# A change to a kernel

A Trainium2 kernel in raw Bass. Each change is traced through the code before it is run; then its result is given, and at the end why.

## The inputs

The reference program's inputs, by name, type and shape:

~~~text
x: float32 [6250, 128]
src: int32 [206250]
dst: int32 [206250]
L0_gnn_W1: float32 [128, 128]
L0_gnn_b1: float32 [128]
L0_gnn_W2: float32 [256, 128]
L0_gnn_b2: float32 [128]
L0_gnn_W3: float32 [128, 128]
L0_gnn_b3: float32 [128]
L1_gnn_we_dst: float32 [128]
L1_gnn_we_src: float32 [128]
L1_gnn_be: float32 []
L1_gnn_w_proj: float32 [128, 128]
L1_gnn_b_proj: float32 [128]
L1_gnn_w1: float32 [256, 128]
L1_gnn_b1: float32 [128]
L1_gnn_w2: float32 [128, 128]
L1_gnn_b2: float32 [128]
L1_gnn_gamma: float32 [128]
L1_gnn_beta: float32 [128]
~~~

## The kernel

This version passes the check below. Parts that the changes do not touch are left out, as marked.

~~~python
import concourse.bass as bass
from concourse import mybir
from contextlib import ExitStack
N = 6250
E = 206250
F = 128
T = 128
TILES = -(-E // T)
PASS = 52
PASSES = TILES // PASS
GT = 4
GROUPS = PASS // GT
# ... lines 13 to 16 left out
ROWS = 124
COLS = TILES // ROWS
CH = 512
CHUNKS = N // CH
SB = CH // 128
STEPS = CHUNKS + 1
BLOCKS = SB * STEPS
NP = BLOCKS * 128
LP, LR = divmod(N - CHUNKS * CH, SB)
EVEN, ODD = (STEPS + 1) // 2, STEPS // 2
RP = 125
TAB = 132
# ... lines 29 to 34 stand in the diff
def build(nc, x, src, dst, W1, b1, W2, b2, W3, b3, we_dst, we_src, be, w_proj, b_proj,
          w1, bb1, w2, bb2, gamma, beta, out):
    fp32, bf16, i32 = mybir.dt.float32, mybir.dt.bfloat16, mybir.dt.int32
    ALU, ACT = mybir.AluOpType, mybir.ActivationFunctionType
    ds = bass.ds
    nc.disable_value_cache = True
    p_tab = nc.dram_tensor("p_tab", (NP, F), fp32, kind="Internal").ap()
    q_tab = nc.dram_tensor("q_tab", (NP, F), fp32, kind="Internal").ap()
    x1_tab = nc.dram_tensor("x1_tab", (NP, TAB), fp32, kind="Internal").ap()
    meta = nc.dram_tensor("meta", (4, TILES * T), bf16, kind="Internal").ap()
# ... lines 45 to 47 left out
    cont_d = nc.dram_tensor("cont_d", (1, TILES), fp32, kind="Internal").ap()
    ctx = ExitStack()
    with ctx:
        def sb(name, shape, dt=fp32):
            return ctx.enter_context(nc.sbuf_tensor(name, shape, dt))
        def sem(name):
            return ctx.enter_context(nc.semaphore(name))
        iota_2 = sb("iota_2", [128, 128, 2])
        iota_w = iota_2[:, :, 0]
        ident, iota_n, ones = sb("ident", [128, 128]), sb("iota_n", [128, 128]), sb("ones", [128, 128])
        W1s, W2s, Wpq, W3s = sb("W1s", [128, 128]), sb("W2s", [128, 2, 128]), sb("Wpq", [128, 2, 128]), sb("W3s", [128, 128])
        wprojs, w1s, w2s = sb("wprojs", [128, 128]), sb("w1s", [128, 2, 128]), sb("w2s", [128, 128])
        brow = sb("brow", [128, 2, 128])
        wsrc_row = sb("wsrc_row", [128, 128])
        wproj0 = sb("wproj0", [128, 128])
        cols = sb("cols", [128, 9])
        B1, B3, BB1, BB2, GAM, BET, WDST, BE, neg_p = (cols[:, i:i + 1] for i in range(9))
        srcT, relT, endT = sb("srcT", [128, TILES], i32), sb("relT", [128, TILES]), sb("endT", [128, TILES])
        rows = sb("rows", [128, TILES])
        cont = rows[0:1, :]
        base = rows[64:65, :].bitcast(i32)
        X = sb("X", [128, BLOCKS, TAB])
# ... lines 70 to 78 left out
        def z(shape, dt=fp32):
            n = 1
            for s in shape:
                n *= s
            words = n if dt != bf16 else n // 2
            assert top[0] + words <= ZW
            part = Z[:, top[0]:top[0] + words]
            top[0] += words
            assert top[0] <= ZW, top[0]
            if dt != fp32:
                part = part.bitcast(dt)
            if len(shape) == 2:
                part = part.rearrange("p (a b) -> p a b", a=shape[0])
            if len(shape) == 3:
                part = part.rearrange("p (a b c) -> p a b c", a=shape[0], b=shape[1])
            return part
        D = z([COLS, T + 2], i32)
# ... lines 96 to 105 stand in the diff
        SQ = [z([CH], bf16) for _ in range(3)]
        OH = [z([CH]) for _ in range(3)]
        M1 = [z([CH]) for _ in range(3)]
        S = [z([CH]) for _ in range(3)]
        STs = [z([CH]) for _ in range(3)]
        EOH = [z([GT, 128]) for _ in range(3)]
# ... lines 112 to 121 left out
        z3 = [z([T]) for _ in range(2)]
        lres = z([SC])
        EW = [z([128]) for _ in range(4)]
        LW = z([2, 128])
        mts = [z([3, T], bf16) for _ in range(2)]
        fw, bk, mM, low, lg = (z([T]) for _ in range(5))
        dif, exd = z([T + 1]), z([T + 1])
        top[0] = z2
# ... lines 130 to 135 stand in the diff
        lprod = [lrows[p][:, SB:2 * SB, :] for p in range(2)]
        run = sb("run", [128, 2, SC + 1])
        sel = sb("sel", [128, SC])
# ... lines 139 to 149 stand in the diff
        bc_in = [sem(f"bc_in{i}") for i in range(2)]
        dist_ok, oh_ok, x_mm, relu_ok, v_mm, scan_ok, s_tr, st_ok, eoh_ok, o_mm, acc_ok = (sem(n) for n in (
            "dist_ok", "oh_ok", "x_mm", "relu_ok", "v_mm", "scan_ok", "s_tr", "st_ok", "eoh_ok", "o_mm", "acc_ok"))
        n1_st, n1_tr, n1_add, n1_bn, stat_ok, sq_ok = (sem(n) for n in ("n1_st", "n1_tr", "n1_add", "n1_bn", "stat_ok", "sq_ok"))
        sc1_ok, nm_ok, lp_ok, ls_ok, cp_ok, n1_t2, x1t_ok, ld_mm, ldb_ok, tab_out = (sem(n) for n in (
            "sc1_ok", "nm_ok", "lp_ok", "ls_ok", "cp_ok", "n1_t2", "x1t_ok", "ld_mm", "ldb_ok", "tab_out"))
        cleared = sem("cleared")
        lw_hi, lw_mid, z3_ok = sem("lw_hi"), sem("lw_mid"), sem("z3_ok")
        meta_in = [sem(f"meta_in{i}") for i in range(2)]
        rows_landed = [sem(f"rows_landed{i}") for i in range(2)]
        ld_put, lw_tr, lw_ok, near_in, lw_in = [sem(f"ld_put{i}") for i in range(2)], sem("lw_tr"), sem("lw_ok"), [sem(f"near_in{i}") for i in range(2)], [sem(f"lw_in{i}") for i in range(2)]
        sq2_a, oh2_ok, z_ld, z_mm, low_ok, lg_ok, sc_ok, last_tr, run_ok, run_tr, cr, dif_ok, exp_ok, ev_tr, ev_ok = (sem(n) for n in (
            "sq2_a", "oh2_ok", "z_ld", "z_mm", "low_ok", "lg_ok", "sc_ok", "last_tr", "run_ok", "run_tr", "cr", "dif_ok", "exp_ok", "ev_tr", "ev_ok"))
        ew_ok, t_mm, sum_ok = sem("ew_ok"), sem("t_mm"), sem("sum_ok")
        y_ok, c_mm, mm_ok, ex_ok, ctx_ok, h1_mm, h1_ok, h2_mm, h2_ok, bn_ok = (sem(n) for n in (
# ... lines 165 to 169 left out
        turns = {e: sem(f"turns_{e}") for e in ("pool", "act", "dve", "dve_waits", "pe", "sp")}
        def after(eng, s, n):
            if not isinstance(n, int) or n > 0:
                eng.wait_ge(s, n)
        def settle(eng, name):
            eng.sem_inc(turns[name], 1)
        def over(eng, full, stages, width=None, tail=None):
            lag = max(k for k, _ in stages)
            first = 4
            def step(h, p, static):
                for k, f in stages:
                    if static and not 0 <= h - k <= full:
                        continue
                    f(h - k, (p - k) % 2, tail if static and h - k == full else width)
            for h in range(first):
                step(h, h % 2, True)
            assert lag <= first and full % 2 == 0
            with eng.Fori(first // 2, full // 2) as i:
                step(i * 2, 0, False)
# ... lines 189 to 203 stand in the diff
            return X[:, ds(h * SB + b, 1), 0:F].rearrange("p a b -> p (a b)")
        def in_order(a):
# ... lines 206 to 250 stand in the diff
                after(sp, x_mm, k - GROUPS + 1)
                for j in range(GT):
                    sp.dma_start(Pwin[:, g * GT + j, :], p_tab[ds(at[j], 128), :]).then_inc(win_in[g], 16)
            def spread(i, half):
                a, b = ((0, 7), (7, GROUPS))[half]
                after(sp, scan_ok, (i - 1) * GROUPS + b)
                for k in range(2):
                    sp.dma_start(bc[:, k, a * CH:b * CH],
                                 meta[k:k + 1, ds(i * (PASS * T) + a * CH, (b - a) * CH)].broadcast_to([128, (b - a) * CH])).then_inc(bc_in[half], 16)
            for k in range(K0):
                i, g = divmod(k, GROUPS)
# ... lines 262 to 267 stand in the diff
                settle(sp, "sp")
                sp.dma_start(x1_tab[ds(h * CH, CH), :].rearrange("(p b) f -> p b f", b=SB), X[:, ds(h * SB, SB), :]).then_inc(tab_out, 16)
            def store_ld(h, p, w):
                sp.wait_ge(ldb_ok, h + 1)
                settle(sp, "sp")
                sp.dma_start(ld_d[:, ds(h * CH, CH)], lrow[p]).then_inc(ld_put[p], 16)
            over(sp, CHUNKS, [(0, store_tab), (1, store_ld)])
            sp.wait_ge(ld_put[0], 16 * EVEN)
            sp.wait_ge(ld_put[1], 16 * ODD)
            def load_group(q, s):
                after(sp, lw_tr, q - 1)
                for c in range(2):
                    at = bases(mybir.EngineType.SP, q * SC + c * HC, HC)
                    for j in range(HC):
                        sp.dma_start(LW[c * HC + j:c * HC + j + 1, s, :], ld_d[0:1, ds(at[j], 128)]).then_inc(lw_in[s], 16)
# ... lines 283 to 296 left out
            def store_out(h, p, w):
                sp.wait_ge(nm2_ok, h + 1)
                settle(sp, "sp")
                if w:
                    sp.dma_start(out[CHUNKS * CH:N - LR, :].rearrange("(p b) f -> p b f", b=SB), outs[p][0:LP]).then_inc(out_done[p], 16)
                    sp.dma_start(out[N - LR:N, :].rearrange("(p b) f -> p b f", b=LR), outs[p][LP:LP + 1, 0:LR, :]).then_inc(out_done[p], 16)
                else:
                    sp.dma_start(out[ds(h * CH, CH), :].rearrange("(p b) f -> p b f", b=SB), outs[p]).then_inc(out_done[p], 16)
            over(sp, CHUNKS, [(0, store_out)], tail=1)
            sp.wait_ge(out_done[0], 16 * (EVEN + 1))
# ... lines 307 to 318 stand in the diff
            nc.gpsimd.memset(ones[:, :], 1.0).then_inc(consts, 1)
# ... lines 320 to 351 stand in the diff
                g = k % GROUPS
                after(pool, x_mm, k - GROUPS + 1)
                for j in range(GT):
                    gather(G[:, g * GT + j, 0:F], q_tab[:, :], k * GT + j).then_inc(landed[g], 16)
            pool.wait_ge(acc_ok, TILES)
            nc.gpsimd.memset(cacc, 0.0).then_inc(cleared, 1)
            nc.gpsimd.memset(LWd, 0.0).then_inc(cleared, 1)
            def src_product(h, p, w):
                pool.wait_ge(nm_ok, h + 1)
                settle(pool, "pool")
# ... lines 362 to 368 stand in the diff
            pool.wait_ge(tab_out, 16 * STEPS)
            for q in range(PASSES * 2):
                for j in range(SC):
                    if j % HC == 0:
                        after(pool, t_mm, (q - 2) * SC + j + HC)
                    gather(G[:, q % 2 * SC + j, :], x1_tab[:, :], q * SC + j).then_inc(rows_landed[q % 2], 16)
# ... lines 375 to 410 stand in the diff
                nc.scalar.activation(SQ[k % 3], bc[:, 0, g * CH:(g + 1) * CH], ACT.Square, bias=neg_p).then_inc(dist_ok, 1)
            def one_hot(k, g):
                act.wait_ge(dist_ok, k + 1)
                nc.scalar.activation(OH[k % 3], SQ[k % 3], ACT.Relu, bias=ones[:, 0:1], scale=-1.0).then_inc(oh_ok, 1)
# ... lines 415 to 419 left out
            def evac(k, g):
# ... lines 421 to 423 left out
                nc.scalar.copy(STs[k % 3], bank[4 + k % 2][:, :]).then_inc(st_ok, 1)
# ... lines 425 to 496 left out
            def relu1(c, p, w):
                act.wait_ge(h1_mm, c + 1)
                after(act, h2_mm, c - 1)
                nc.scalar.activation(h1[p][:, 0:w], bank[2 + p][:, 0:w], ACT.Relu, bias=BB1).then_inc(h1_ok, 1)
            def relu2(c, p, w):
                act.wait_ge(h2_mm, c + 1)
                settle(act, "act")
                nc.scalar.activation(H[:, ds(c * CH, w)], bank[4 + p][:, 0:w], ACT.Relu, bias=BB2).then_inc(h2_ok, 1)
            over(act, CHUNKS, [(0, spread_inv), (1, expo), (2, relu1), (3, relu2)], width=CH, tail=N - CHUNKS * CH)
            act.wait_ge(aff_ok, 2)
            nc.scalar.activation(scl[:, :], bnmv[:, 1:2], ACT.Sqrt, bias=eps[:, :]).then_inc(aff_ok, 1)
            act.wait_ge(aff_ok, 7)
            def affine(h, p, w):
                after(act, n2_tr, h - 1)
                settle(act, "act")
                nc.scalar.activation(by_block(stg[p][:, :]), in_order(H[:, ds(h * CH, CH)]), ACT.Identity, bias=shf[:, :], scale=scl[:, :]).then_inc(n2_st, 1)
            over(act, CHUNKS, [(0, affine)])
            act.wait_ge(stat2_ok, 1)
# ... lines 515 to 537 stand in the diff
                for c in range(COLS):
                    u = n * 4 + c // 4
                    if c % 4 == 0:
# ... lines 541 to 554 stand in the diff
                pe.wait_ge(win_in[g], i * 64 + 64)
                pe.wait_ge(oh_ok, k + 1)
                for j in range(GT):
                    o = bank[k % 2][:, j * 128:(j + 1) * 128]
                    nc.tensor.matmul(o, G[:, g * GT + j, 0:F], ident[:, :], start=True, stop=False)
                    last = nc.tensor.matmul(o, Pwin[:, g * GT + j, :], OH[k % 3][:, j * 128:(j + 1) * 128], start=False, stop=True)
                last.then_inc(x_mm, 1)
            def mm3(k, g):
                after(pe, scan_ok, k - 1)
                pe.wait_ge(relu_ok, k + 1)
                nc.tensor.matmul(bank[2 + k % 2][:, :], W3s[:, :], M1[k % 3], start=True, stop=True).then_inc(v_mm, 1)
            def tr_s(k, g):
# ... lines 567 to 569 left out
                for j in range(GT):
                    last = nc.tensor.transpose(bank[4 + k % 2][:, j * 128:(j + 1) * 128], S[k % 3][:, j * 128:(j + 1) * 128], ident[:, :])
                last.then_inc(s_tr, 1)
            def pick(k, g):
# ... lines 574 to 576 left out
                for j in range(GT):
                    last = nc.tensor.matmul(bank[6 + k % 2][:, j * 128:(j + 1) * 128], STs[k % 3][:, j * 128:(j + 1) * 128],
# ... lines 579 to 581 left out
            def tr_1(h, p, w):
                pe.wait_ge(n1_st, h + 1)
                after(pe, n1_add, h - 1)
                for b in range(SB):
                    last = nc.tensor.transpose(bank[p][:, b * 128:(b + 1) * 128], stg[p][:, b * 128:(b + 1) * 128], ident[:, :])
                last.then_inc(n1_tr, 1)
            over(pe, CHUNKS, [(0, tr_1)])
            def tr_2(h, p, w):
                pe.wait_ge(nm_ok, h + 1)
                after(pe, x1t_ok, h - 1)
                for b in range(SB):
                    last = nc.tensor.transpose(bank[2 + p][:, b * 128:(b + 1) * 128], nrm[p][:, b, :], ident[:, :])
# ... lines 594 to 660 left out
            def mm_c(c, p, w):
                after(pe, y_ok, c - 1)
                after(pe, rec_ok, c - 1)
                nc.tensor.matmul(bank[p][:, 0:w], wprojs[:, :], cacc[:, ds(c * CH, w)], start=True, stop=True)
                nc.tensor.matmul(bank[6 + p][:, 0:w], ones[0:1, :], inv[:, ds(c * CH, w)], start=True, stop=True).then_inc(c_mm, 1)
            def mm_h1(c, p, w):
                pe.wait_ge(ctx_ok, c + 1)
                after(pe, h1_ok, c - 1)
                nc.tensor.matmul(bank[2 + p][:, 0:w], w1s[:, 0, :], ctxb[p][:, 0:w], start=True, stop=False)
                nc.tensor.matmul(bank[2 + p][:, 0:w], w1s[:, 1, :], accT[:, ds(c * CH, w)], start=False, stop=True).then_inc(h1_mm, 1)
            def mm_h2(c, p, w):
                pe.wait_ge(h1_ok, c + 1)
# ... lines 673 to 678 stand in the diff
                pe.wait_ge(n2_st, h + 1)
                after(pe, n2_add, h - 1)
                for b in range(SB):
                    last = nc.tensor.transpose(bank[p][:, b * 128:(b + 1) * 128], stg[p][:, b * 128:(b + 1) * 128], ident[:, :])
                last.then_inc(n2_tr, 1)
            over(pe, CHUNKS, [(0, tr_3)])
        @block.vector
        def _(dve):
            v = nc.vector
            done = [0]
            def chain(ins):
                done[0] += 1
# ... lines 691 to 715 stand in the diff
            chain(v.tensor_scalar(contS[R, :], rel[R, :, T - 1:T].rearrange("p c e -> p (c e)"), 0.0, None, ALU.not_equal))
# ... lines 717 to 730 stand in the diff
                dve.wait_ge(v_mm, k + 1)
                v.tensor_tensor_scan(out=S[k % 3], data0=bc[:, 1, g * CH:(g + 1) * CH], data1=bank[2 + k % 2][:, :],
                                     initial=NEG if k == 0 else S[(k - 1) % 3][:, CH - 1:CH], op0=ALU.add, op1=ALU.max).then_inc(scan_ok, 1)
            def ends(*tiles):
                def f(k, g):
                    for j in tiles:
                        made = v.tensor_scalar(EOH[k % 3][:, j, :], iota_w, endT[:, k * GT + j:k * GT + j + 1], None, ALU.is_equal)
                    if j == GT - 1:
                        made.then_inc(eoh_ok, 1)
                return f
            def add_up(j):
                def f(k, g):
                    if j == 0:
                        at[0] = bases(mybir.EngineType.DVE, k * GT, GT)
                        dve.wait_ge(o_mm, k + 1)
                    win = accT[:, ds(at[0][j], 128)]
                    after(dve, acc_ok, k * GT + j)
                    v.tensor_tensor(win, win, bank[6 + k % 2][:, j * 128:(j + 1) * 128], ALU.add).then_inc(acc_ok, 1)
# ... lines 749 to 751 left out
                def f(h, p, w):
                    dve.wait_ge(sem_tr, h + 1)
                    xs = step_of(h)
                    v.tensor_tensor(xs, xs, bank[p][:, :].rearrange("p (b f) -> p b f", b=SB), ALU.add).then_inc(sem_add, 1)
                return f
            def row_stats(sem_add, sem_bn):
                def f(h, p, w):
                    dve.wait_ge(sem_add, h + 1)
                    settle(dve, "dve_waits")
                    for b in range(SB):
                        v.bn_stats(stats[:, ds(h * SB + b, 1), :].rearrange("p a b -> p (a b)"), block_of(h, b)).then_inc(sem_bn, 1)
                return f
            def moments(sem_bn, ready):
                dve.wait_ge(sem_bn, BLOCKS)
                me, ve, mo, vo = (stats[:, :, k] for k in (1, 2, 4, 5))
                chain(v.tensor_tensor(tmp[:, :], me, mo, ALU.subtract))
                chain(v.tensor_tensor(mean[:, :], me, mo, ALU.add))
                chain(v.tensor_tensor(var[:, :], ve, vo, ALU.add))
                chain(v.tensor_tensor(tmp[:, :], tmp[:, :], tmp[:, :], ALU.mult))
                chain(v.tensor_scalar(mean[:, :], mean[:, :], 0.5, None, ALU.mult))
                chain(v.tensor_scalar(tmp[:, :], tmp[:, :], 0.25, None, ALU.mult))
                v.scalar_tensor_tensor(out=var[:, :], in0=var[:, :], scalar=1.0 / F, in1=tmp[:, :], op0=ALU.mult, op1=ALU.add).then_inc(ready, 1)
            def scales(sq):
# ... lines 775 to 781 stand in the diff
            def scale_step(done, scaled):
                def f(h, p, w):
                    after(dve, done, h - 1)
                    v.tensor_tensor(stg[p][:, :].rearrange("p (b f) -> p b f", b=SB), step_of(h),
                                    rstd[:, ds(h * SB, SB)].unsqueeze(2).broadcast_to([128, SB, F]), ALU.mult).then_inc(scaled, 1)
                return f
            def shifted(p, h, to):
                return v.tensor_tensor(to, stg[p][:, :].rearrange("p (b f) -> p b f", b=SB),
# ... lines 790 to 830 left out
            def split_windows(q, s):
                dve.wait_ge(lw_hi, q + 1)
                after(dve, lw_ok, q)
                v.tensor_tensor(lres, bank[7][:, 64:64 + SC], part(s, 0), ALU.subtract).then_inc(lw_mid, 1)
# ... lines 835 to 837 left out
                v.tensor_tensor(part(s, 2), lres, part(s, 1), ALU.subtract).then_inc(lw_ok, 1)
            def weigh(t, s, j):
# ... lines 840 to 842 left out
                v.tensor_scalar(EW[t % 4], iota_w, relT[:, t:t + 1], evr[:, s, 0, j:j + 1], ALU.is_equal, ALU.mult).then_inc(ew_ok, 1)
            def sum_up(t, s, j, at):
                win = cacc[:, ds(at, 128)]
                if j + 4 > SC:
                    after(dve, sum_ok, t)
                dve.wait_ge(t_mm, t + 1)
# ... lines 849 to 854 stand in the diff
            for q in range(2 * PASSES):
                s = q % 2
                softmax(q, s)
# ... lines 858 to 868 left out
            def ratio(c, p, w):
# ... lines 870 to 872 left out
                v.tensor_tensor(Y[p][:, 0:w], bank[p][:, 0:w], rec[p][:, 0:w], ALU.mult).then_inc(y_ok, 1)
# ... lines 874 to 878 left out
            def elu(c, p, w):
                dve.wait_ge(ex_ok, c + 1)
                dve.wait_ge(mm_ok, c + 1)
                after(dve, h1_mm, c - 1)
                v.scalar_tensor_tensor(out=ctxb[p][:, 0:w], in0=ex[p][:, 0:w], scalar=-1.0, in1=mx[p][:, 0:w], op0=ALU.add, op1=ALU.add).then_inc(ctx_ok, 1)
            def col_stats(c, p, w):
# ... lines 885 to 890 stand in the diff
            dve.wait_ge(bn_ok, CHUNKS + 1)
            v.bn_aggr(bnmv[:, :], bnst[:, :, :].rearrange("p a b -> p (a b)")).then_inc(aff_ok, 2)
            dve.wait_ge(aff_ok, 3)
            v.reciprocal(scl[:, :], scl[:, :]).then_inc(aff_ok, 1)
            dve.wait_ge(aff_ok, 4)
            v.tensor_tensor(scl[:, :], scl[:, :], GAM, ALU.mult).then_inc(aff_ok, 1)
            dve.wait_ge(aff_ok, 5)
            v.scalar_tensor_tensor(out=shf[:, :], in0=bnmv[:, 0:1], scalar=-1.0, in1=scl[:, :], op0=ALU.mult, op1=ALU.mult).then_inc(aff_ok, 1)
            dve.wait_ge(aff_ok, 6)
            v.tensor_tensor(shf[:, :], shf[:, :], BET, ALU.add).then_inc(aff_ok, 1)
# ... lines 901 to 926 left out
~~~

## The check

Each version is built for the chip and then run in the instruction-level simulator with its race detector on. The run must end, and the outputs must be finite and agree with the reference within bounds. A version can fail by a data race, a semaphore race, a deadlock, NaN or inf, wrong values, a read of memory that it has not written, or a refusal by the build. The simulator fills memory that was never written with NaN and refuses most reads of bytes that still belong to an earlier tile.

## Change 1, to the kernel above

~~~diff
--- before.py
+++ after.py
@@ -29,6 +29,7 @@
 EPS = 1e-5
 SLOPE = 0.01
 NEG = -1.0e38
+X_TURNS = ((0, 1), (2, 4), (6, 8, 10), (3, 5, 7), (9, 11, 12))
 K0 = PASSES * GROUPS
 assert TILES == PASS * PASSES == ROWS * COLS and PASS == GT * GROUPS
 assert CHUNKS % 2 == 0 and LP > 0 and LR > 0 and N % RP == 0
@@ -96,10 +97,9 @@
         S0 = z([COLS, T], i32)
         srcF, rel, relend, flag = z([COLS, T]), z([COLS, T]), z([COLS, T]), z([COLS, T])
         metaS = z([4, COLS, T], bf16)
-        contS = z([COLS])
         xTs = [z([CH]) for _ in range(2)]
-        hTs = [z([CH]) for _ in range(2)]
-        pqs = [z([SB, 256]) for _ in range(2)]
+        pqs = [z([SB, 256]) for _ in range(4)]
+        W1T, Wf = z([128]), z([256])
         top[0] = 0
         Pwin = z([PASS, 128])
         bc = z([2, PASS * T], bf16)
@@ -130,6 +130,7 @@
         rec, Y, mn, mx, ex, ctxb, h1 = ([z([CH]) for _ in range(2)] for _ in range(7))
         outs = [z([SB, 128]) for _ in range(2)]
         inv = z([N])[0:1, :]
+        contS = sb("contS", [128, COLS])
         dens = sb("dens", [128, N // RP])
         stg = [sb(f"stg{i}", [128, CH]) for i in range(2)]
         lrow = [lrows[p].rearrange("p a b -> p (a b)")[0:1, 0:CH] for p in range(2)]
@@ -139,11 +140,13 @@
         carry = sb("carry", [128, 1])
         evr = sb("evr", [128, 2, 2, SC])
         bank = [ctx.enter_context(nc.psum_tensor(f"bank{i}", [128, 512], fp32)) for i in range(8)]
-        weights_in, x_in, lists_in, base_in, rows_in = (sem(n) for n in ("weights_in", "x_in", "lists_in", "base_in", "rows_in"))
-        consts, pads, prep = sem("consts"), sem("pads"), sem("prep")
-        x_st = [sem(f"x_st{i}") for i in range(2)]
-        xt_tr, xt_cp, h_mm, h_ev, pq_mm, pq_ev = (sem(n) for n in ("xt_tr", "xt_cp", "h_mm", "h_ev", "pq_mm", "pq_ev"))
-        pq_out = [sem(f"pq_out{i}") for i in range(2)]
+        weights_in, first_in, src_in, dst_in, base_in, rows_in = (sem(n) for n in ("weights_in", "first_in", "src_in", "dst_in", "base_in", "rows_in"))
+        x_in = [sem(f"x_in{i}") for i in range(len(X_TURNS))]
+        consts, pads, prep, ident_ok, wsub_ok = sem("consts"), sem("pads"), sem("prep"), sem("ident_ok"), sem("wsub_ok")
+        wproj_ok = sem("wproj_ok")
+        w1_tr, w1_cp, fold_mm, fold_ok = sem("w1_tr"), sem("w1_cp"), sem("fold_mm"), sem("fold_ok")
+        xt_tr, xt_cp, pq_mm, pq_ev = (sem(n) for n in ("xt_tr", "xt_cp", "pq_mm", "pq_ev"))
+        pq_out = [sem(f"pq_out{i}") for i in range(4)]
         meta_out, cont_out, list_tr, list_ev = sem("meta_out"), sem("cont_out"), sem("list_tr"), sem("list_ev")
         landed = [sem(f"landed{g}") for g in range(GROUPS)]
         win_in = [sem(f"win_in{g}") for g in range(GROUPS)]
@@ -189,15 +192,31 @@
                 step(i * 2 + 1, 1, False)
             for h in range(full, full + 1 + lag):
                 step(h, h % 2, True)
+        def in_turn(n, stages):
+            for step in range(n + max(k for k, _ in stages)):
+                for k, f in stages:
+                    if 0 <= step - k < n:
+                        f(step - k)
         def groups(stages):
-            for step in range(K0 + max(k for k, _ in stages)):
-                for k, f in stages:
-                    if 0 <= step - k < K0:
-                        f(step - k, (step - k) % GROUPS)
+            in_turn(K0, [(k, lambda n, f=f: f(n, n % GROUPS)) for k, f in stages])
         def bases(engine, t, n):
             _, got = nc.values_load_multi_w_load_instructions(base[0:1, ds(t, n)], engines=(engine,), min_val=0, max_val=NP - 128,
                                                              skip_runtime_bounds_check_because="a destination is a node, so below N")
             return got
+        def load_x(eng, turn):
+            for h in X_TURNS[turn]:
+                if h < CHUNKS:
+                    eng.dma_start(X[:, h * SB:(h + 1) * SB, 0:F], x[h * CH:(h + 1) * CH, :].rearrange("(p b) f -> p b f", b=SB)).then_inc(x_in[turn], 16)
+                else:
+                    eng.dma_start(X[0:LP, SB * CHUNKS:BLOCKS, 0:F], x[CHUNKS * CH:N - LR, :].rearrange("(p b) f -> p b f", b=SB)).then_inc(x_in[turn], 16)
+                    eng.dma_start(X[LP:LP + 1, SB * CHUNKS:SB * CHUNKS + LR, 0:F], x[N - LR:N, :].rearrange("(p b) f -> p b f", b=LR)).then_inc(x_in[turn], 16)
+        def x_ready(eng, h):
+            for turn, steps in enumerate(X_TURNS):
+                if h in steps:
+                    eng.wait_ge(x_in[turn], 16 * (len(steps) + (CHUNKS in steps)))
+        def lists_out(eng, ks):
+            for k in ks:
+                eng.dma_start(meta[k, :].rearrange("(c p e) -> p c e", p=ROWS, e=T), metaS[0:ROWS, k]).then_inc(meta_out, 16)
         def step_of(h):
             return X[:, ds(h * SB, SB), 0:F]
         def block_of(h, b):
@@ -206,45 +225,25 @@
             return a.rearrange("f (q b) -> f q b", b=SB)
         def by_block(a):
             return a.rearrange("f (b q) -> f q b", b=SB)
-        def stage(eng, unit, parity):
-            def f(h, p, w):
-                if p == parity:
-                    after(eng, xt_tr, h - 1)
-                    settle(eng, ("pool", "dve_waits")[parity])
-                    unit.tensor_copy(stg[p][:, :].rearrange("p (b f) -> p b f", b=SB), step_of(h)).then_inc(x_st[p], 2)
-            return f
         def part(s, k):
             return LWd[:, s, k:k + (SP3 + 3) * (SC - 1) + 1:SP3 + 3]
         block = ctx.enter_context(nc.Block())
         @block.sync
         def _(sp):
-            for h in range(CHUNKS):
-                sp.dma_start(X[:, h * SB:(h + 1) * SB, 0:F], x[h * CH:(h + 1) * CH, :].rearrange("(p b) f -> p b f", b=SB)).then_inc(x_in, 16)
-            sp.wait_ge(pads, 5)
-            sp.dma_start(X[0:LP, SB * CHUNKS:BLOCKS, 0:F], x[CHUNKS * CH:N - LR, :].rearrange("(p b) f -> p b f", b=SB)).then_inc(x_in, 16)
-            sp.dma_start(X[LP:LP + 1, SB * CHUNKS:SB * CHUNKS + LR, 0:F], x[N - LR:N, :].rearrange("(p b) f -> p b f", b=LR)).then_inc(x_in, 16)
-            with nc.allow_non_contiguous_dma(reason="one number for each tile"):
-                sp.dma_start(base[:, 0:TILES - 1], dst[0:(TILES - 1) * T].rearrange("(t e) -> e t", e=T)[0:1, :]).then_inc(base_in, 16)
-                sp.dma_start(base[:, TILES - 1:TILES], dst[(TILES - 1) * T:(TILES - 1) * T + 1].rearrange("(a n) -> a n", a=1)).then_inc(base_in, 16)
-            def store_pq(h, p, w):
+            for turn in range(3):
+                load_x(sp, turn)
+            def store_pq(h):
                 sp.wait_ge(pq_ev, 2 * h + 2)
-                settle(sp, "sp")
-                for tab, o in ((p_tab, 0), (q_tab, 128)):
-                    sp.dma_start(tab[ds(h * CH, CH), :].rearrange("(p b) f -> p b f", b=SB),
-                                 pqs[p][:, :, o:o + 128]).then_inc(pq_out[p], 16)
-            over(sp, CHUNKS, [(0, store_pq)])
-            sp.wait_ge(prep, 7)
-            for k in range(4):
-                sp.dma_start(meta[k, :].rearrange("(c p e) -> p c e", p=ROWS, e=T), metaS[0:ROWS, k]).then_inc(meta_out, 16)
-            with nc.allow_non_contiguous_dma(reason="one number for each tile"):
-                sp.dma_start(cont_d[0, :].rearrange("(c p) -> p c", p=ROWS), contS[0:ROWS, :]).then_inc(cont_out, 16)
-            sp.wait_ge(cont_out, 16)
-            sp.dma_start(cont, cont_d[:, :]).then_inc(rows_in, 16)
+                for tab, o in ((q_tab, 128), (p_tab, 0)):
+                    sp.dma_start(tab[h * CH:(h + 1) * CH, :].rearrange("(p b) f -> p b f", b=SB),
+                                 pqs[h % 4][:, :, o:o + 128]).then_inc(pq_out[h % 4], 16)
+            in_turn(STEPS, [(0, store_pq)])
+            sp.wait_ge(prep, 6)
+            lists_out(sp, (0, 1))
             sp.wait_ge(meta_out, 64)
             sp.wait_ge(base_in, 32)
-            sp.wait_ge(pq_out[0], 32 * EVEN)
-            sp.wait_ge(pq_out[1], 32 * ODD)
-            sp.wait_ge(cont_out, 16)
+            for p in range(4):
+                sp.wait_ge(pq_out[p], 32 * len(range(p, STEPS, 4)))
             sp.wait_ge(list_tr, 3 * COLS)
             def windows(k, g):
                 at = bases(mybir.EngineType.SP, k * GT, GT)
@@ -262,6 +261,11 @@
                 if g in (0, 7):
                     spread(i, g // 7)
                 windows(k, g)
+                if k == GROUPS:
+                    with nc.allow_non_contiguous_dma(reason="one number for each tile"):
+                        sp.dma_start(cont_d[0, :].rearrange("(c p) -> p c", p=ROWS), contS[0:ROWS, :]).then_inc(cont_out, 16)
+                    sp.wait_ge(cont_out, 16)
+                    sp.dma_start(cont, cont_d[:, :]).then_inc(rows_in, 16)
             def store_tab(h, p, w):
                 sp.wait_ge(cp_ok, h + 1)
                 sp.wait_ge(ls_ok, h + 1)
@@ -307,12 +311,22 @@
             sp.wait_ge(out_done[1], 16 * ODD)
         @block.gpsimd
         def _(pool):
+            whole = ROWS * T
+            end = (COLS - 1) * whole
             nc.gpsimd.memset(ident[:, :], 0.0).then_inc(turns["pool"], 1)
-            nc.gpsimd.memset(D[:, :, :], -1).then_inc(pads, 1)
-            nc.gpsimd.memset(S0[:, :, :], 0).then_inc(pads, 1)
-            nc.gpsimd.memset(X[:, SB * CHUNKS:BLOCKS, 0:F], 0.0).then_inc(pads, 1)
-            nc.gpsimd.memset(X[:, :, F + 1:TAB], 0.0).then_inc(pads, 1)
-            nc.gpsimd.memset(X[:, :, F:F + 1], 1.0).then_inc(pads, 1)
+            pool.wait_ge(turns["pool"], 1)
+            nc.gpsimd.affine_select(out=ident[:, :], in_=ident[:, :], compare_op=ALU.not_equal, fill=1.0, base=0,
+                                    pattern=[[-1, 128]], channel_multiplier=1).then_inc(ident_ok, 1)
+            pool.wait_ge(pads, 4)
+            pool.dma_start(S0[0:ROWS, 0:COLS - 1, :], src[0:end].rearrange("(c p e) -> p c e", p=ROWS, e=T)).then_inc(src_in, 16)
+            pool.dma_start(S0[0:ROWS - 1, COLS - 1, :], src[end:(TILES - 1) * T].rearrange("(p e) -> p e", e=T)).then_inc(src_in, 16)
+            pool.dma_start(S0[ROWS - 1:ROWS, COLS - 1, 0:E - (TILES - 1) * T], src[(TILES - 1) * T:E].rearrange("(a n) -> a n", a=1)).then_inc(src_in, 16)
+            load_x(pool, 4)
+            pool.dma_start(D[0:1, 0, 1:T + 2], dst[0:T + 1].rearrange("(a n) -> a n", a=1)).then_inc(dst_in, 16)
+            pool.dma_start(D[1:ROWS, 0, 0:T + 2], bass.AP(dst.tensor, T - 1, [[T, ROWS - 1], [1, T + 2]])).then_inc(dst_in, 16)
+            pool.dma_start(D[0:ROWS, 1:COLS - 1, 0:T + 2], bass.AP(dst.tensor, whole - 1, [[T, ROWS], [whole, COLS - 2], [1, T + 2]])).then_inc(dst_in, 16)
+            pool.dma_start(D[0:ROWS - 1, COLS - 1, 0:T + 2], bass.AP(dst.tensor, end - 1, [[T, ROWS - 1], [1, T + 2]])).then_inc(dst_in, 16)
+            pool.dma_start(D[ROWS - 1:ROWS, COLS - 1, 0:E - (TILES - 1) * T + 1], dst[(TILES - 1) * T - 1:E].rearrange("(a n) -> a n", a=1)).then_inc(dst_in, 16)
             nc.gpsimd.iota(iota_n[:, :], pattern=[[1, 128]], base=0, channel_multiplier=0, allow_small_or_imprecise_dtypes=True).then_inc(consts, 1)
             nc.gpsimd.iota(iota_2[:, :, :], pattern=[[1, 128], [0, 2]], base=0, channel_multiplier=0, allow_small_or_imprecise_dtypes=True).then_inc(consts, 1)
             nc.gpsimd.iota(neg_p, pattern=[[0, 1]], base=0, channel_multiplier=-1, allow_small_or_imprecise_dtypes=True).then_inc(consts, 1)
@@ -320,32 +334,18 @@
             nc.gpsimd.memset(sel[:, :], 1.0).then_inc(turns["pool"], 1)
             nc.gpsimd.memset(eps[:, :], EPS).then_inc(consts, 1)
             nc.gpsimd.memset(run[:, :, :], NEG).then_inc(consts, 1)
-            nc.gpsimd.memset(brow[:, 1, :], 0.0).then_inc(consts, 1)
             pool.wait_ge(turns["pool"], 2)
             nc.gpsimd.affine_select(out=sel[:, :], in_=sel[:, :], compare_op=ALU.is_ge, fill=0.0, base=0,
                                     pattern=[[-3, SC]], channel_multiplier=1).then_inc(turns["pool"], 1)
             pool.wait_ge(turns["pool"], 3)
             nc.gpsimd.affine_select(out=sel[:, :], in_=sel[:, :], compare_op=ALU.is_ge, fill=0.0, base=2,
                                     pattern=[[3, SC]], channel_multiplier=-1).then_inc(consts, 1)
-            nc.gpsimd.affine_select(out=ident[:, :], in_=ident[:, :], compare_op=ALU.not_equal, fill=1.0, base=0,
-                                    pattern=[[-1, 128]], channel_multiplier=1).then_inc(consts, 1)
-            pool.wait_ge(pads, 2)
-            whole = ROWS * T
-            end = (COLS - 1) * whole
-            pool.dma_start(D[0:1, 0, 1:T + 2], dst[0:T + 1].rearrange("(a n) -> a n", a=1)).then_inc(lists_in, 16)
-            pool.dma_start(D[1:ROWS, 0, 0:T + 2], bass.AP(dst.tensor, T - 1, [[T, ROWS - 1], [1, T + 2]])).then_inc(lists_in, 16)
-            pool.dma_start(D[0:ROWS, 1:COLS - 1, 0:T + 2], bass.AP(dst.tensor, whole - 1, [[T, ROWS], [whole, COLS - 2], [1, T + 2]])).then_inc(lists_in, 16)
-            pool.dma_start(D[0:ROWS - 1, COLS - 1, 0:T + 2], bass.AP(dst.tensor, end - 1, [[T, ROWS - 1], [1, T + 2]])).then_inc(lists_in, 16)
-            pool.dma_start(D[ROWS - 1:ROWS, COLS - 1, 0:E - (TILES - 1) * T + 1], dst[(TILES - 1) * T - 1:E].rearrange("(a n) -> a n", a=1)).then_inc(lists_in, 16)
-            pool.dma_start(S0[0:ROWS, 0:COLS - 1, :], src[0:end].rearrange("(c p e) -> p c e", p=ROWS, e=T)).then_inc(lists_in, 16)
-            pool.dma_start(S0[0:ROWS - 1, COLS - 1, :], src[end:(TILES - 1) * T].rearrange("(p e) -> p e", e=T)).then_inc(lists_in, 16)
-            pool.dma_start(S0[ROWS - 1:ROWS, COLS - 1, 0:E - (TILES - 1) * T], src[(TILES - 1) * T:E].rearrange("(a n) -> a n", a=1)).then_inc(lists_in, 16)
+            nc.gpsimd.memset(X[:, :, F + 1:TAB], 0.0).then_inc(consts, 1)
+            nc.gpsimd.memset(X[:, :, F:F + 1], 1.0).then_inc(consts, 1)
             nc.gpsimd.memset(accT[:, :], 0.0).then_inc(cleared, 1)
-            pool.wait_ge(x_in, 16 * (STEPS + 1))
-            over(pool, CHUNKS, [(0, stage(pool, nc.gpsimd, 0))])
             pool.wait_ge(list_ev, 4)
-            pool.wait_ge(pq_out[0], 32 * EVEN)
-            pool.wait_ge(pq_out[1], 32 * ODD)
+            for p in range(4):
+                pool.wait_ge(pq_out[p], 32 * len(range(p, STEPS, 4)))
             def gather(to, of, t):
                 return pool.indirect_dma_start(to, None, of, bass.IndirectOffsetOnAxis(ap=srcT[:, t:t + 1], axis=0))
             for k in range(PASSES * GROUPS):
@@ -362,7 +362,7 @@
                 after(pool, ls_ok, h - 1)
                 settle(pool, "pool")
                 nc.gpsimd.tensor_tensor(lprod[p], nrm[p], wsrc_row[:, :].unsqueeze(1).broadcast_to([128, SB, F]), ALU.mult).then_inc(lp_ok, 1)
-            pool.wait_ge(weights_in, 16 * 18)
+            pool.wait_ge(weights_in, 16 * 14)
             over(pool, CHUNKS, [(0, src_product)])
             for g in range(GROUPS):
                 pool.wait_ge(landed[g], 64 * PASSES)
@@ -375,36 +375,47 @@
         @block.scalar
         def _(act):
             for to, of in ((W1s[:, :], W1[:, :]), (W2s[:, :, :], W2.rearrange("(a k) n -> k a n", a=2)),
-                           (W3s[:, :], W3[:, :]), (wprojs[0:127, :], w_proj[1:128, :]),
-                           (wprojs[127:128, :], b_proj.rearrange("(a n) -> a n", a=1)), (wproj0[:, :], w_proj[0:1, :].broadcast_to([128, 128])),
-                           (w1s[:, :, :], w1.rearrange("(a k) n -> k a n", a=2)), (w2s[:, :], w2[:, :]),
-                           (brow[:, 0, :], b2.rearrange("(a n) -> a n", a=1).broadcast_to([128, 128])),
-                           (wsrc_row[:, :], we_src.rearrange("(a n) -> a n", a=1).broadcast_to([128, 128]))):
-                act.dma_start(to, of).then_inc(weights_in, 16)
-            with nc.allow_non_contiguous_dma(reason="a few vectors"):
-                for to, of in ((B1, b1), (B3, b3), (BB1, bb1), (BB2, bb2), (GAM, gamma),
-                               (BET, beta), (WDST, we_dst)):
-                    act.dma_start(to, of.rearrange("(n a) -> n a", a=1)).then_inc(weights_in, 16)
-                act.dma_start(BE, be.rearrange("(n a) -> n a", a=1).broadcast_to([128, 1])).then_inc(weights_in, 16)
-            act.wait_ge(weights_in, 16 * 18)
-            act.wait_ge(consts, 9)
-            def x_evac(h, p, w):
+                           (brow[:, 0, :], b2.rearrange("(a n) -> a n", a=1).broadcast_to([128, 128]))):
+                act.dma_start(to, of).then_inc(first_in, 16)
+            with nc.allow_non_contiguous_dma(reason="a vector"):
+                act.dma_start(B1, b1.rearrange("(n a) -> n a", a=1)).then_inc(first_in, 16)
+            load_x(act, 3)
+            act.wait_ge(w1_tr, 1)
+            nc.scalar.copy(W1T, bank[6][:, 0:128]).then_inc(w1_cp, 1)
+            def x_evac(h):
                 act.wait_ge(xt_tr, h + 1)
-                after(act, h_mm, h - 1)
-                nc.scalar.copy(xTs[p], bank[p][:, :]).then_inc(xt_cp, 1)
-            def h_evac(h, p, w):
-                act.wait_ge(h_mm, h + 1)
                 after(act, pq_mm, h - 1)
-                nc.scalar.activation(hTs[p], bank[2 + p][:, :], ACT.Identity, bias=B1).then_inc(h_ev, 1)
+                nc.scalar.copy(xTs[h % 2], bank[h % 2][:, :]).then_inc(xt_cp, 1)
             def keep_list(to, n):
                 for c in range(0, COLS, 4):
                     w = min(4, COLS - c)
                     act.wait_ge(list_tr, n * COLS + c + w)
                     nc.scalar.copy(to[:, c * ROWS:(c + w) * ROWS], bank[6 + (n * 4 + c // 4) % 2][:, 0:w * ROWS]).then_inc(list_ev, 1)
-            keep_list(srcT, 0)
-            over(act, CHUNKS, [(0, x_evac), (1, h_evac)])
+            def x_evacs(h):
+                x_evac(h)
+                if h == 7:
+                    keep_list(srcT, 0)
+            in_turn(STEPS, [(0, x_evacs)])
+            with nc.allow_non_contiguous_dma(reason="one number for each tile"):
+                act.dma_start(base[:, 0:TILES - 1], dst[0:(TILES - 1) * T].rearrange("(t e) -> e t", e=T)[0:1, :]).then_inc(base_in, 16)
+                act.dma_start(base[:, TILES - 1:TILES], dst[(TILES - 1) * T:(TILES - 1) * T + 1].rearrange("(a n) -> a n", a=1)).then_inc(base_in, 16)
+            act.dma_start(W3s[:, :], W3[:, :]).then_inc(weights_in, 16)
             keep_list(relT, 1)
             keep_list(endT, 2)
+            act.wait_ge(prep, 6)
+            lists_out(act, (2, 3))
+            for to, of in ((wprojs[0:127, :], w_proj[1:128, :]),
+                           (wprojs[127:128, :], b_proj.rearrange("(a n) -> a n", a=1)), (wproj0[:, :], w_proj[0:1, :].broadcast_to([128, 128])),
+                           (w1s[:, :, :], w1.rearrange("(a k) n -> k a n", a=2)), (w2s[:, :], w2[:, :]),
+                           (wsrc_row[:, :], we_src.rearrange("(a n) -> a n", a=1).broadcast_to([128, 128]))):
+                act.dma_start(to, of).then_inc(weights_in, 16)
+            with nc.allow_non_contiguous_dma(reason="a few vectors"):
+                for to, of in ((B3, b3), (BB1, bb1), (BB2, bb2), (GAM, gamma),
+                               (BET, beta), (WDST, we_dst)):
+                    act.dma_start(to, of.rearrange("(n a) -> n a", a=1)).then_inc(weights_in, 16)
+                act.dma_start(BE, be.rearrange("(n a) -> n a", a=1).broadcast_to([128, 1])).then_inc(weights_in, 16)
+            act.wait_ge(weights_in, 16 * 14)
+            act.wait_ge(consts, 9)
             def distance(k, g):
                 if g in (0, 7):
                     act.wait_ge(bc_in[g // 7], k // GROUPS * 32 + 32)
@@ -515,23 +526,28 @@
             nc.scalar.activation(tmp[:, :], var[:, :], ACT.Sqrt, bias=eps[:, :]).then_inc(sq2_ok, 1)
         @block.tensor
         def _(pe):
-            pe.wait_ge(consts, 9)
-            def tr_x(h, p, w):
-                pe.wait_ge(x_st[p], h - p + 2)
+            pe.wait_ge(ident_ok, 1)
+            pe.wait_ge(first_in, 64)
+            nc.tensor.transpose(bank[6][:, 0:128], W1s[:, :], ident[:, :]).then_inc(w1_tr, 1)
+            pe.wait_ge(wsub_ok, 1)
+            pe.wait_ge(w1_cp, 1)
+            wpq = Wpq[:, :, :].rearrange("k a n -> k (a n)")
+            nc.tensor.matmul(bank[6][:, 256:512], B1.broadcast_to([128, 128]), wpq, start=True, stop=True)
+            nc.tensor.matmul(bank[7][:, 0:256], W1T, wpq, start=True, stop=True).then_inc(fold_mm, 1)
+            def tr_x(h):
+                x_ready(pe, h)
                 after(pe, xt_cp, h - 1)
                 for b in range(SB):
-                    last = nc.tensor.transpose(bank[p][:, b * 128:(b + 1) * 128], stg[p][:, b * 128:(b + 1) * 128], ident[:, :])
+                    last = nc.tensor.transpose(bank[h % 2][:, b * 128:(b + 1) * 128], X[:, h * SB + b, 0:F], ident[:, :])
                 last.then_inc(xt_tr, 1)
-            def mm_h(h, p, w):
+            def mm_pq(h):
+                if h == 0:
+                    pe.wait_ge(fold_ok, 2)
                 pe.wait_ge(xt_cp, h + 1)
-                after(pe, h_ev, h - 1)
-                nc.tensor.matmul(bank[2 + p][:, :], W1s[:, :], xTs[p], start=True, stop=True).then_inc(h_mm, 1)
-            def mm_pq(h, p, w):
-                pe.wait_ge(h_ev, h + 1)
                 after(pe, pq_ev, 2 * h - 2)
                 for b in range(SB):
-                    last = nc.tensor.matmul(bank[4 + 2 * p + b // 2][:, b % 2 * 256:(b % 2 + 1) * 256], hTs[p][:, b * 128:(b + 1) * 128],
-                                            Wpq[:, :, :].rearrange("k a n -> k (a n)"), start=True, stop=True)
+                    last = nc.tensor.matmul(bank[2 + h % 2 * 2 + b // 2][:, b % 2 * 256:(b % 2 + 1) * 256], xTs[h % 2][:, b * 128:(b + 1) * 128],
+                                            Wf, start=True, stop=True)
                 last.then_inc(pq_mm, 1)
             def tr_list(of, n, need):
                 pe.wait_ge(prep, need)
@@ -541,14 +557,16 @@
                         after(pe, list_ev, u - 1)
                     nc.tensor.transpose(bank[6 + u % 2][:, c % 4 * ROWS:(c % 4 + 1) * ROWS], of[0:ROWS, c, :],
                                         ident[0:ROWS, 0:ROWS]).then_inc(list_tr, 1)
-            tr_list(srcF, 0, 1)
-            pe.wait_ge(weights_in, 16 * 18)
-            pe.wait_ge(prep, 2)
-            pe.wait_ge(list_ev, 4)
-            over(pe, CHUNKS, [(0, tr_x), (1, mm_h), (2, mm_pq)])
+            def mm_pqs(h):
+                mm_pq(h)
+                if h == 6:
+                    tr_list(srcF, 0, 1)
+            in_turn(STEPS, [(0, tr_x), (1, mm_pqs)])
+            tr_list(rel, 1, 2)
+            tr_list(relend, 2, 5)
             pe.wait_ge(pq_ev, 2 * STEPS)
-            tr_list(rel, 1, 3)
-            tr_list(relend, 2, 6)
+            pe.wait_ge(weights_in, 16)
+            pe.wait_ge(consts, 9)
             def pre(k, g):
                 i = k // GROUPS
                 pe.wait_ge(landed[g], i * 64 + 64)
@@ -673,6 +691,7 @@
                 after(pe, h2_ok, c - 1)
                 nc.tensor.matmul(bank[4 + p][:, 0:w], w2s[:, :], h1[p][:, 0:w], start=True, stop=True).then_inc(h2_mm, 1)
             pe.wait_ge(sum_ok, TILES)
+            pe.wait_ge(wproj_ok, 1)
             pe.wait_ge(inv_in, 16)
             over(pe, CHUNKS, [(0, mm_c), (2, mm_h1), (3, mm_h2)], width=CH, tail=N - CHUNKS * CH)
             def tr_3(h, p, w):
@@ -691,25 +710,35 @@
                 ins.then_inc(turns["dve"], 1)
                 dve.wait_ge(turns["dve"], done[0])
             R = slice(0, ROWS)
-            dve.wait_ge(lists_in, 16 * 8)
-            v.tensor_copy(srcF[R], S0[R]).then_inc(prep, 1)
-            dve.wait_ge(weights_in, 16 * 18)
-            dve.wait_ge(consts, 9)
+            v.memset(S0[96:ROWS, COLS - 1, :], 0).then_inc(pads, 1)
+            v.memset(D[96:ROWS, COLS - 1, :], -1).then_inc(pads, 1)
+            v.memset(D[0:1, 0, 0:1], -1).then_inc(pads, 1)
+            v.memset(X[:, SB * CHUNKS:BLOCKS, 0:F], 0.0).then_inc(pads, 1)
+            v.memset(brow[:, 1, :], 0.0).then_inc(pads, 1)
+            dve.wait_ge(first_in, 64)
             v.tensor_copy(Wpq[:, 1, :], W2s[:, 1, :])
-            v.tensor_tensor(wprojs[0:127, :], wprojs[0:127, :], wproj0[0:127, :], ALU.subtract)
-            v.tensor_tensor(Wpq[:, 0, :], W2s[:, 0, :], W2s[:, 1, :], ALU.subtract).then_inc(prep, 1)
-            def ev_pq(h, p, w):
+            v.tensor_tensor(Wpq[:, 0, :], W2s[:, 0, :], W2s[:, 1, :], ALU.subtract).then_inc(wsub_ok, 1)
+            dve.wait_ge(fold_mm, 1)
+            dve.wait_ge(pads, 5)
+            bias = brow[:, :, :].rearrange("p a n -> p (a n)")
+            v.tensor_copy(Wf, bank[7][:, 0:256]).then_inc(fold_ok, 1)
+            v.tensor_tensor(bias, bias, bank[6][:, 256:512], ALU.add).then_inc(fold_ok, 1)
+            dve.wait_ge(fold_ok, 2)
+            def ev_pq(h):
                 dve.wait_ge(pq_mm, h + 1)
-                after(dve, pq_out[p], (h - p) * 16)
+                after(dve, pq_out[h % 4], h // 4 * 32)
                 for c in range(2):
-                    v.tensor_tensor(pqs[p][:, 2 * c:2 * c + 2, :], bank[4 + 2 * p + c][:, :].rearrange("p (b n) -> p b n", b=2),
-                                    brow[:, :, :].rearrange("p a n -> p (a n)").unsqueeze(1).broadcast_to([128, 2, 256]), ALU.add).then_inc(pq_ev, 1)
-            dve.wait_ge(x_in, 16 * (STEPS + 1))
-            over(dve, CHUNKS, [(0, stage(dve, v, 1)), (3, ev_pq)])
+                    v.tensor_tensor(pqs[h % 4][:, 2 * c:2 * c + 2, :], bank[2 + h % 2 * 2 + c][:, :].rearrange("p (b n) -> p b n", b=2),
+                                    bias.unsqueeze(1).broadcast_to([128, 2, 256]), ALU.add).then_inc(pq_ev, 1)
+                if h == 2:
+                    dve.wait_ge(src_in, 16 * 3)
+                    v.tensor_copy(srcF[R], S0[R]).then_inc(prep, 1)
+            in_turn(STEPS, [(0, ev_pq)])
             here, before, next_ = D[R, :, 1:T + 1], D[R, :, 0:T], D[R, :, 2:T + 2]
+            dve.wait_ge(dst_in, 16 * 5)
             v.tensor_tensor(rel[R], here, D[R, :, 1:2].broadcast_to([ROWS, COLS, T]), ALU.subtract).then_inc(prep, 1)
             chain(v.tensor_tensor(flag[R], here, before, ALU.not_equal))
-            dve.wait_ge(prep, 3)
+            dve.wait_ge(prep, 2)
             v.tensor_copy(metaS[R, 0], rel[R])
             v.tensor_scalar(metaS[R, 3], rel[R], 0.0, NEG, ALU.not_equal, ALU.mult)
             chain(v.tensor_scalar(metaS[R, 1], flag[R], NEG, None, ALU.mult))
@@ -717,14 +746,13 @@
             v.scalar_tensor_tensor(out=contS[R, :], in0=contS[R, :], scalar=NEG, in1=metaS[R, 1, :, 0:1].rearrange("p c e -> p (c e)"),
                                    op0=ALU.mult, op1=ALU.add).then_inc(prep, 1)
             chain(v.tensor_tensor(flag[R], next_, here, ALU.not_equal))
+            chain(v.scalar_tensor_tensor(out=relend[R], in0=rel[R], scalar=1.0, in1=flag[R], op0=ALU.add, op1=ALU.mult))
+            v.tensor_scalar(relend[R], relend[R], -1.0, None, ALU.add).then_inc(prep, 2)
             v.tensor_scalar(metaS[R, 2], flag[R], NEG, None, ALU.mult).then_inc(prep, 1)
-            chain(v.scalar_tensor_tensor(out=relend[R], in0=rel[R], scalar=1.0, in1=flag[R], op0=ALU.add, op1=ALU.mult))
-            chain(v.tensor_scalar(relend[R], relend[R], -1.0, None, ALU.add))
-            v.engine_nop().then_inc(prep, 2)
             dve.wait_ge(list_ev, 12)
-            dve.wait_ge(rows_in, 16)
             dve.wait_ge(base_in, 32)
             dve.wait_ge(cleared, 1)
+            dve.wait_ge(consts, 9)
             at = {}
             def scan(k, g):
                 after(dve, scan_ok, k)
@@ -775,7 +803,6 @@
                 dve.wait_ge(sq, 1)
                 chain(v.reciprocal(rstd[:, :], tmp[:, :]))
                 chain(v.scalar_tensor_tensor(out=nmr[:, :], in0=mean[:, :], scalar=-1.0, in1=rstd[:, :], op0=ALU.mult, op1=ALU.mult))
-            dve.wait_ge(x_in, 16 * (STEPS + 1))
             over(dve, CHUNKS, [(0, add_to_x(n1_tr, n1_add)), (1, row_stats(n1_add, n1_bn))])
             moments(n1_bn, stat_ok)
             scales(sq_ok)
@@ -849,6 +876,7 @@
                 v.scalar_tensor_tensor(out=win, in0=win, scalar=evr[:, s, 1, j:j + 1], in1=bank[t % 4][:, 0:128],
                                        op0=ALU.mult, op1=ALU.add).then_inc(sum_ok, 1)
             dve.wait_ge(ls_ok, STEPS)
+            dve.wait_ge(rows_in, 16)
             dve.wait_ge(cleared, 3)
             for s in range(2):
                 split_windows(s, s)
@@ -885,6 +913,8 @@
                 dve.wait_ge(h2_ok, c + 1)
                 settle(dve, "dve_waits")
                 v.bn_stats(bnst[:, ds(c, 1), :].rearrange("p a b -> p (a b)"), H[:, ds(c * CH, w)]).then_inc(bn_ok, 1)
+            dve.wait_ge(weights_in, 16 * 14)
+            v.tensor_tensor(wprojs[0:127, :], wprojs[0:127, :], wproj0[0:127, :], ALU.subtract).then_inc(wproj_ok, 1)
             dve.wait_ge(den_in, 16)
             v.reciprocal(dens[0:RP, :], dens[0:RP, :]).then_inc(inv_ok, 1)
             over(dve, CHUNKS, [(0, ratio), (0, signs), (1, elu), (4, col_stats)], width=CH, tail=N - CHUNKS * CH)
~~~

### Trace

1. Hunks in order.
 - X_TURNS: 13 steps in five turns.
 - Arena `Z`: `contS`, `hTs` out; `pqs` 2→4; `W1T`, `Wf` in; `contS` becomes its own SBUF tensor.
 - Semaphores: `x_in` ×5, `first_in`, `src_in`, `dst_in`, `ident_ok`, `wsub_ok`, `wproj_ok`, `w1_*`, `fold_*`, `pq_out` ×4.
 - Helpers: `in_turn`, `load_x`, `x_ready`, `lists_out`; `stage` goes.
 - SP: x turns 0–2, unrolled table stores, `cont` round trip moved to `k == GROUPS`.
 - Pool: `ident` first, list loads, turn 4, `consts` recounted.
 - ACT: weights in two sets, turn 3, `W1T`, base loads, half the lists.
 - PE: folds W1 into Wpq, transposes X directly. DVE: pads, fold, `ev_pq`, relend order, late wprojs subtraction, `rows_in` moved.

2. Arena space and aliases, in words: D 1690, S0 ends 3354, srcF 5018, rel 6682, relend 8346, flag 10010, metaS 13338, xTs 14362, pqs 18458, W1T 18586, Wf 18842. The second phase reaches 13312 after `bc` and 21760 after EOH, so the new end is below a size already asserted. Are old bytes still read when Pwin and bc land? SP first waits `prep` 6, `meta_out` 64, all four `pq_out` and `list_tr` 39. SQ, OH, M1, S and STs follow `bc_in`, hence SP. `contS`, read late, left the arena. Ordered.

3. Counts. `first_in`: W1, W2, b2, b1 = 64. `consts`: iota_n, iota_2, neg_p, ones, eps, run, sel, two X memsets = 9. `weights_in`: W3, six more, six vectors, BE = 14. `prep`: srcF 1, rel 2, contS 3, relend `then_inc(prep, 2)` 5, metaS[2] 6; `tr_list(relend, 2, 5)` fits, and in-place relend follows a `chain`. `x_in[4]`: 16·(3+1) = 64, four DMAs. `meta_out`: two each from SP and ACT, 64.

4. Padding. LP, LR = 26, 2. DVE memsets S0 and D over [96:124] of column 12, D[0,0,0], X blocks 48–51; pool waits `pads` 4 before any load onto them. The last tile has 42 edges; D positions 43–129 keep -1. Partitions 124–127 are unread through R. Every byte read has a writer.

5. Fold. PE transposes W1 into bank6[0:128]; ACT copies it and raises `w1_cp`; PE then writes bank6[256:512] and bank7[0:256] after `wsub_ok`. `matmul(W1T, wpq)` gives W1·Wpq; `B1.broadcast_to` gives the b1·Wpq row on every partition. DVE waits `fold_mm` and reads bank 7, then 6. The Trainium skill's TensorE page says matmuls complete in program order, so one increment on the second covers both. `brow[:, 1]` and b2 are covered by `pads` 5 and `first_in` 64. `mm_pq(0)` waits `fold_ok` 2. Values match the former two-step product.

6. Pipeline. h=0: tr_x to bank 0 after `x_in[0]`, x_evac, mm_pq to banks 2,3, ev_pq into pqs[0]. h=2: tr_x needs `xt_cp` 1, x_evac needs `pq_mm` 1, mm_pq needs `pq_ev` 2. h=4: ev_pq needs `pq_out[0]` 32, both stores of h=0. h=12: `pq_out[0]` 96, three earlier visits. Final counts are 128, 96, 96, 96. Each later store follows that wait, so these counts cannot mix.

7. Deadlock around srcF? DVE copies it after ev_pq(2), waiting `src_in` 48. PE reaches `tr_list` after mm_pq(6), ACT `keep_list` after x_evac(7). x_evac(7) needs `pq_mm` 6, from mm_pq(5), and `xt_tr` 8 from tr_x(7), which PE issues before mm_pq(6). No cycle. List banks 6/7 are free since `fold_ok` 2.

8. Removed waits. DVE no longer waits x; its X update follows `n1_tr` from PE, which passed every `x_ready`. `rows_in` now precedes softmax; `cont` readers in the omitted lines are not judged. `wprojs` is subtracted after `weights_in` 224, and PE waits `wproj_ok` before mm_c.

9. `weights_in` on PE: `pe.wait_ge(weights_in, 16)`, meant for W3. ACT issues `act.dma_start(W3s[:, :], W3[:, :]).then_inc(weights_in, 16)`, then keep_list twice, waits `prep` 6, and issues thirteen more DMAs on the same semaphore. Does anything make W3 land before these start? `list_tr` and `prep` depend on PE and DVE only; ACT's first wait on the semaphore is `16 * 14`, after the last issue. Does PE's wait come before them? PE's last list transpose raises `list_tr` 39, which frees ACT; PE then waits `pq_ev` 26, already reached, and may be at its wait of 16, or past it, while ACT issues. No order either way.

10. Hence 16 may be made of W3's increments or another load's. The Trainium skill's DMA page says completion is not FIFO per issuing engine, that a wait on a semaphore shared by DMAs in flight can pass early, and asks for one semaphore per in-flight slot. Issue on one ACT queue does not close it.

11. Is W3 itself read too soon? mm3 waits `relu_ok`, from ACT, which waited `weights_in` 224 before `distance`. The data is ordered, so no data race or wrong value follows; the ambiguous wait remains. Other partial DMA waits (`x_in` by turn, `src_in` against `dst_in`, `first_in`, `base_in` 32) all take full counts.

12. Weighing. Folding, aliases, banks and counts hold. The single open fault is the wait of 16 on a semaphore with fourteen unordered DMA increments, which holds in the program order whatever the timing. In practice W3 would land long before, so a check that judges only observed arrivals may let it through. A semaphore race is the forecast.

Verdict before the run: it fails with a semaphore race (chance of passing: 39 in 100).

### Result

The version failed with a semaphore race.

~~~text
SemaphoreRace: Activation (I-31430) increments semaphore 100:weights_in from 16 to 32 and is not ordered after PE (I-36380)'s wait for it >= 16, which can be met by Activation (I-31410) (incremented it to 16) and also by this update: on hardware the wait may pass after either.
~~~

## Trying a fix

Steps 9 and 10 found it. Activation I-31410 is the W3 load that brings `weights_in` to 16, I-31430 a later load that brings it to 32, and PE I-36380 is `pe.wait_ge(weights_in, 16)`. W3 needs a semaphore of its own, leaving thirteen loads, 208, for the three full waits.

~~~diff
--- before.py
+++ after.py
@@ -144,5 +144,5 @@
         x_in = [sem(f"x_in{i}") for i in range(len(X_TURNS))]
         consts, pads, prep, ident_ok, wsub_ok = sem("consts"), sem("pads"), sem("prep"), sem("ident_ok"), sem("wsub_ok")
-        wproj_ok = sem("wproj_ok")
+        wproj_ok, w3_in = sem("wproj_ok"), sem("w3_in")
         w1_tr, w1_cp, fold_mm, fold_ok = sem("w1_tr"), sem("w1_cp"), sem("fold_mm"), sem("fold_ok")
         xt_tr, xt_cp, pq_mm, pq_ev = (sem(n) for n in ("xt_tr", "xt_cp", "pq_mm", "pq_ev"))
@@ -363,5 +363,5 @@
                 settle(pool, "pool")
                 nc.gpsimd.tensor_tensor(lprod[p], nrm[p], wsrc_row[:, :].unsqueeze(1).broadcast_to([128, SB, F]), ALU.mult).then_inc(lp_ok, 1)
-            pool.wait_ge(weights_in, 16 * 14)
+            pool.wait_ge(weights_in, 16 * 13)
             over(pool, CHUNKS, [(0, src_product)])
             for g in range(GROUPS):
@@ -400,5 +400,5 @@
                 act.dma_start(base[:, 0:TILES - 1], dst[0:(TILES - 1) * T].rearrange("(t e) -> e t", e=T)[0:1, :]).then_inc(base_in, 16)
                 act.dma_start(base[:, TILES - 1:TILES], dst[(TILES - 1) * T:(TILES - 1) * T + 1].rearrange("(a n) -> a n", a=1)).then_inc(base_in, 16)
-            act.dma_start(W3s[:, :], W3[:, :]).then_inc(weights_in, 16)
+            act.dma_start(W3s[:, :], W3[:, :]).then_inc(w3_in, 16)
             keep_list(relT, 1)
             keep_list(endT, 2)
@@ -415,5 +415,5 @@
                     act.dma_start(to, of.rearrange("(n a) -> n a", a=1)).then_inc(weights_in, 16)
                 act.dma_start(BE, be.rearrange("(n a) -> n a", a=1).broadcast_to([128, 1])).then_inc(weights_in, 16)
-            act.wait_ge(weights_in, 16 * 14)
+            act.wait_ge(weights_in, 16 * 13)
             act.wait_ge(consts, 9)
             def distance(k, g):
@@ -566,5 +566,5 @@
             tr_list(relend, 2, 5)
             pe.wait_ge(pq_ev, 2 * STEPS)
-            pe.wait_ge(weights_in, 16)
+            pe.wait_ge(w3_in, 16)
             pe.wait_ge(consts, 9)
             def pre(k, g):
@@ -914,5 +914,5 @@
                 settle(dve, "dve_waits")
                 v.bn_stats(bnst[:, ds(c, 1), :].rearrange("p a b -> p (a b)"), H[:, ds(c * CH, w)]).then_inc(bn_ok, 1)
-            dve.wait_ge(weights_in, 16 * 14)
+            dve.wait_ge(weights_in, 16 * 13)
             v.tensor_tensor(wprojs[0:127, :], wprojs[0:127, :], wproj0[0:127, :], ALU.subtract).then_inc(wproj_ok, 1)
             dve.wait_ge(den_in, 16)
~~~

`w3_in` receives one increment of 16, so PE's wait has only one meaning, and PE itself waits before `mm3` reads `W3s`. The remaining `weights_in` loads are six matrix or row loads, six vectors and `BE`: thirteen, which all three waits now take in full. The cost is one extra semaphore. The printed partial DMA waits show no second such slip; a fault in left-out lines or a later phase, hidden by this early stop, remains the main risk. Chance of passing: 85 in 100.

The patched version passed the check.

The patched version passed, so the run bears out the forecast that no fault hidden by the early stop would fail this check; it was not run on a chip. The patch cures the fault: `w3_in` has one DMA increment, and the three `weights_in` waits take all thirteen remaining loads. PE's early wait for W3 alone is kept, and no overlap is given up. The printed lines show no other place to mend.

## Why change 1 failed

The message names an increment that is not ordered after the wait and can also meet it. The rule behind it is wider: a wait for at least a count is safe against a further increment that is ordered after the wait, or after the increments that the wait counted. The thirteen later loads on `weights_in` were ordered after neither, as steps 9 and 10 trace. Before the change, `pe.wait_ge(weights_in, 16 * 18)` took the full count.

By the code a chip would lose no data: `pre` waits `oh_ok`, which ACT raises only after its own full wait on `weights_in`, W3 included. Only the checker objects; no chip was run.

The trace in hindsight. The forecast was right, and deciding steps 9 and 10 hold. Step 9's clause that `list_tr` and `prep` depend on PE and DVE only is too narrow: `tr_list` also waits `list_ev` from ACT, and DVE waits `src_in` and `dst_in` before it raises `prep`. None of these waits for W3 to land, so the conclusion stands. The recount agrees: Z ends at 18842 words against 21760, `first_in` 64, `consts` 9, `prep` 6, `pq_out` 128, 96, 96, 96; `weights_in` is 224 in the failing version and 208 in the patched version.

Step 11 takes `relu_ok` to be ACT's from omitted lines, but the printed `oh_ok` wait in `pre` carries the same order. Step 8 left the omitted readers of `cont` open; the patched version keeps the moved `rows_in` wait and passed. Step 12's remark that W3 would land long before is a guess, and its doubt whether the checker sees the race is settled by the message.

To carry over. When loads that share one semaphore are split so that a reader waits for only the first, check that the later increments are ordered after that wait or after the first load's completion; otherwise the wait needs the full count or the load its own semaphore.
